# A change to a kernel

A Trainium2 kernel in raw Bass. Each change is traced through the code before it is run; then its result is given, and at the end why.

## The inputs

From the reference program:

~~~python
kernel_name = 'mk_adj_resnorm_d2_adj_r2_572398'
_drawn_inputs = setup_inputs
def setup_inputs(seed: int=0):
    np.random.seed(seed)
    _w = jnp.asarray
    def _rec_inputs():
        import jax
        import jax.numpy as jnp
        _gk = jax.random.key(seed)
        x = -0.0002928 + 1 * jax.random.normal(jax.random.fold_in(_gk, 1), (4096, 256), jnp.float32)
        _a = jax.random.bernoulli(jax.random.fold_in(_gk, 2), 0.000488281, (4096, 4096))
        _a = jnp.logical_or(_a, jnp.eye(4096, dtype=bool))
        _af = _a.astype(jnp.float32)
        _af = _af * jax.random.uniform(jax.random.fold_in(_gk, 3), (4096, 4096), jnp.float32, 0.05, 1)
        adj = _af
        return (x, adj)
    x, adj = _rec_inputs()
    def _L0_gnn_setup():
        import jax, jax.numpy as jnp
        import numpy as np
        N = 4096
        IN_F = 256
        OUT_F = 256
        key = jax.random.key(seed)
        k1, k2, k3, k4 = jax.random.split(key, 4)
        input = jax.random.normal(k1, (N, IN_F), dtype=jnp.float32)
        adj = jax.random.uniform(k2, (N, N), dtype=jnp.float32)
        W = jax.random.normal(k3, (OUT_F, IN_F), dtype=jnp.float32) / np.sqrt(IN_F)
        b = jax.random.normal(k4, (OUT_F,), dtype=jnp.float32) * 0.01
        return {'input': input, 'adj': adj, 'W': W, 'b': b}
    _L0_gnn_all = _L0_gnn_setup()
    _L0_gnn_in = {k: v for k, v in _L0_gnn_all.items() if k in ('W', 'b')}
    del _L0_gnn_all
    def _L1_gnn_setup():
        import jax, jax.numpy as jnp
        import numpy as np
        EPS = 1e-08
        key = jax.random.key(seed)
        k1, k2, k3, k4 = jax.random.split(key, 4)
        N, IN, OUT = (4096, 256, 256)
        x = jax.random.normal(k1, (N, IN), dtype=jnp.float32)
        adj = jax.random.uniform(k2, (N, N), dtype=jnp.float32)
        W = jax.random.normal(k3, (OUT, IN), dtype=jnp.float32) * (1.0 / np.sqrt(IN))
        b = jax.random.normal(k4, (OUT,), dtype=jnp.float32) * 0.01
        return {'x': x, 'adj': adj, 'W': W, 'b': b}
    _L1_gnn_all = _L1_gnn_setup()
    _L1_gnn_in = {k: v for k, v in _L1_gnn_all.items() if k in ('W', 'b')}
    del _L1_gnn_all
    return {'x': x, 'adj': adj, 'L0_gnn_W': _L0_gnn_in['W'], 'L0_gnn_b': _L0_gnn_in['b'], 'L1_gnn_W': _L1_gnn_in['W'], 'L1_gnn_b': _L1_gnn_in['b']}
def setup_inputs(seed=0):
    import zlib
    import numpy as np
    out = dict(_drawn_inputs(seed))
    spreads = {}
    factors = {'L0_gnn_b': 6.01, 'L1_gnn_b': 8.0}
    for name, (base, spread) in spreads.items():
        noise = np.random.default_rng([zlib.crc32(name.encode()), seed]).standard_normal(out[name].shape)
        drawn = base * np.exp(spread * noise) if base else spread * noise
        out[name] = jnp.asarray(drawn.astype(out[name].dtype))
    for name, factor in factors.items():
        out[name] = (out[name] * factor).astype(out[name].dtype)
    return out
~~~

## The kernel

This version passes the check below. Parts that the changes do not touch are left out, as marked.

~~~python
from contextlib import ExitStack
import concourse.bass as bass
from concourse import mybir
F32 = mybir.dt.float32
F32R = mybir.dt.float32r
ALU = mybir.AluOpType
ACT = mybir.ActivationFunctionType
P = 128
N = 4096
F = 256
LAYERS = 2
FH = F // P
WIDE = 512
ROWS = N // WIDE
IB = WIDE // P
JB = 4
CH = N // P // JB
RAW = 4
SPLIT = 2
LN_EPS = 1e-5
DEG_EPS = 1e-8
EARLY = 3
WARM = 9
SQUARE = 32
PART = WIDE // 2
QUADS = P // SQUARE
assert SPLIT <= EARLY < RAW and CH % RAW == 0 and CH % SPLIT == 0 and IB == JB
def same(g, n):
    return isinstance(g, int) and g == n
def graph_layers(nc, x, adj_t, w_t, biases, deg_turned, out):
    out_v = out.rearrange("(r b p) f -> r p b f", p=P, b=IB)
    with ExitStack() as ctx:
        def sb(name, shape, dt=F32):
            return ctx.enter_context(nc.sbuf_tensor(name, shape, dt))
        def psum(name, shape):
            return ctx.enter_context(nc.psum_tensor(name, shape, F32))
        def sem(name):
            return ctx.enter_context(nc.semaphore(name))
# ... lines 39 to 44 left out
        deg_acc = sb("deg_acc", [P, JB * WIDE])
# ... lines 46 to 48 left out
        w_hi = sb("w_hi", [P, LAYERS, FH * F], F32R)
        w_lo = sb("w_lo", [P, LAYERS, FH * F], F32R)
        bias = sb("bias", [P, LAYERS, F])
        summed = sb("summed", [P, IB, F])
        done = sb("done", [P, IB, F])
        w_raw = done[:, :, :].rearrange("p (l h) o -> p l (h o)", l=LAYERS)
        deg_quad = sb("deg_quad", [P, QUADS, IB])
        deg_four = sb("deg_four", [P, QUADS, IB])
        deg = sb("deg", [P, IB])
        eps = sb("eps", [P, 2])
        stats = sb("stats", [P, IB, 6])
        mean_var = sb("mean_var", [P, IB, 2])
        root = sb("root", [P, 2, IB])
        rstd = sb("rstd", [P, IB])
        shift = sb("shift", [P, IB])
        dis = sb("dis", [P, N // P])
        gathered = psum("gathered", [P, 2, FH * WIDE])
        lin = psum("lin", [P, IB, F])
        raw_loaded = [sem(f"raw_loaded{s}") for s in range(RAW)]
# ... lines 68 to 70 left out
        w_loaded = sem("w_loaded")
# ... lines 72 to 74 left out
        lo_ready = sem("lo_ready")
# ... lines 76 to 84 left out
        w_hi_ready = sem("w_hi_ready")
        w_lo_ready = sem("w_lo_ready")
        constants_ready = sem("constants_ready")
        deg_added = sem("deg_added")
        deg_folded = sem("deg_folded")
        deg_part_ready = sem("deg_part_ready")
        deg_quad_ready = sem("deg_quad_ready")
        deg_stored = sem("deg_stored")
        deg_returned = sem("deg_returned")
        deg_ready = sem("deg_ready")
        gath_hi_ready = sem("gath_hi_ready")
        gath_lo_ready = sem("gath_lo_ready")
# ... lines 97 to 115 left out
        block_done = sem("block_done")
        last_done = sem("last_done")
        last_lin = [lin[:, 0, :], lin[:, 2, :], gathered[:, 0, 0:F], gathered[:, 0, WIDE:WIDE + F]]
        parts = [(0, 0), (0, 1), (1, 0), (1, 1)]
        def part(i, h):
            return slice(h * WIDE + i * PART, h * WIDE + (i + 1) * PART)
        def half(t, s, h, n):
            return t[:, s, h * n:(h + 1) * n]
        def piece_ready(engine, of_pieces, of_chunks, q):
            if q % JB < JB - 1:
                engine.wait_ge(of_pieces, q - q // JB + 1)
            else:
                engine.wait_ge(of_chunks, q // JB + 1)
        with nc.Block() as block:
            @block.sync
            def _(sp):
                def load_chunk(g, row, k):
                    sp.dma_start(raw[:, k % RAW, :].rearrange("p (j i) -> p j i", j=JB),
                                 adj_t[row, k]).then_inc(raw_loaded[k % RAW], 16)
                def return_degrees(g):
                    sp.wait_ge(deg_quad_ready, g + 1)
                    sp.dma_start(deg_turned, deg_quad[:, :, :]).then_inc(deg_stored, 16)
                    sp.wait_ge(deg_stored, 16 * (g + 1))
                    for m in range(QUADS):
                        sp.dma_start(deg_four[m * SQUARE:(m + 1) * SQUARE, :, :],
                                     deg_turned[:, m, :].rearrange("(q r) b -> r q b", q=QUADS)
                                     ).then_inc(deg_returned, 16)
                def load_row_layer0(g):
                    for k in range(CH):
                        before = k - RAW
                        if before >= 1:
                            sp.wait_ge(deg_added, (CH - 1) * g + before)
                        elif before == 0:
                            sp.wait_ge(deg_added, (CH - 1) * g + 1)
                        else:
                            sp.wait_ge(deg_added, (CH - 1) * (g - 1) + before + CH)
                        load_chunk(g, g, k)
                        if k == RAW - 1:
                            return_degrees(g - 1)
                def load_row_layer1(g, store):
                    for k in range(CH):
                        sp.wait_ge(lo_ready, CH * g + k - RAW + 1)
                        load_chunk(g, g - ROWS, k)
                        if store and k == 1:
                            store_row(g - 2)
                def store_row(g):
                    sp.wait_ge(rows_done, g + 1)
                    sp.dma_start(out_v[g - ROWS], done[:, :, :]).then_inc(out_stored, 16)
                def load_piece(q):
                    k, j = divmod(q, JB)
                    sp.dma_start(half(raw, k, j, WIDE), adj_t[0, k, :, j, :]).then_inc(piece_loaded[q], 16)
                load_piece(0)
                sp.dma_start(rows[:, 1, :], x[:, 1, :]).then_inc(x_first_loaded[1], 16)
                load_piece(1)
                sp.dma_start(rows[:, 2:JB, :], x[:, 2:JB, :]).then_inc(x_loaded[0], 16)
                load_piece(2)
                load_piece(3)
                for k in range(1, CH):
                    blocks = slice(k * JB, (k + 1) * JB)
                    sp.dma_start(rows[:, blocks, :], x[:, blocks, :]).then_inc(x_loaded[k], 16)
                    if k < EARLY:
                        for q in range(k * JB, (k + 1) * JB):
                            load_piece(q)
                        continue
                    if k >= RAW:
                        sp.wait_ge(deg_added, max(k - RAW, 1))
                    load_chunk(0, 0, k)
                    if k == 5:
                        sp.dma_start(w_raw, w_t.rearrange("l p h o -> p l (h o)")).then_inc(w_loaded, 16)
                        sp.dma_start(bias[:, :, :], biases.partition_broadcast(P)).then_inc(bias_loaded, 16)
                with sp.Fori(1, ROWS) as g:
                    load_row_layer0(g)
                for k in range(CH):
                    if k < RAW:
                        sp.wait_ge(deg_added, (CH - 1) * (ROWS - 1) + k - RAW + CH)
                    else:
                        sp.wait_ge(lo_ready, CH * ROWS + k - RAW + 1)
                    load_chunk(ROWS, 0, k)
                    if k == RAW - 1:
                        return_degrees(ROWS - 1)
                load_row_layer1(ROWS + 1, store=False)
                with sp.Fori(ROWS + 2, 2 * ROWS) as g:
                    load_row_layer1(g, store=True)
                store_row(2 * ROWS - 2)
                for b in range(2):
                    sp.wait_ge(block_done, b + 1)
                    sp.dma_start(out_v[ROWS - 1, :, b, :], done[:, b, :]).then_inc(out_stored, 16)
                sp.wait_ge(last_done, 1)
                sp.dma_start(out_v[ROWS - 1, :, 3, :], done[:, 3, :]).then_inc(out_stored, 16)
                sp.wait_ge(out_stored, 16 * (ROWS - 1 + IB))
            @block.scalar
            def _(act):
                def split_chunk(g, k):
                    act.wait_ge(raw_loaded[k % RAW], 16 * (CH // RAW * g + k // RAW + (k % RAW >= EARLY)))
                    if not (isinstance(g, int) and CH * g + k < SPLIT):
                        act.wait_ge(hi_used, CH * g + k - SPLIT + 1)
                        act.wait_ge(lo_ready, CH * g + k - SPLIT + 1)
                    nc.scalar.copy(adj_hi[:, k % SPLIT, :], raw[:, k % RAW, :]).then_inc(hi_ready, 1)
                def split_gathered(g):
                    act.wait_ge(chunk_used, CH * (g + 1))
                    if not same(g, 0):
                        act.wait_ge(lin_ready, IB * g)
                    nc.scalar.copy(gath_hi[:, :], gathered[:, g % 2, :]).then_inc(gath_hi_ready, 1)
                def normalise(g, row, layer):
                    act.wait_ge(shift_ready, g + 1)
                    if layer == 1 and not same(g, ROWS):
                        act.wait_ge(out_stored, 16 * (g - ROWS))
                    for b in range(IB):
                        into = rows[:, row * IB + b, :] if layer == 0 else done[:, b, :]
                        last = nc.scalar.activation(into, summed[:, b, :], ACT.Identity,
                                                    bias=shift[:, b:b + 1], scale=rstd[:, b:b + 1])
                    last.then_inc(rows_done, 1)
                def roots(g, layer):
                    act.wait_ge(row_moments, IB * (g + 1))
                    if layer == 0:
                        nc.scalar.activation(root[:, 1, :], deg[:, :], ACT.Sqrt, bias=eps[:, 1:2])
                    nc.scalar.activation(root[:, 0, :], mean_var[:, :, 1], ACT.Sqrt,
                                         bias=eps[:, 0:1]).then_inc(root_ready, 1)
                def row(g, layer, first=False):
                    at_roots, at_normalise = (7, 7) if first else (5, 6)
                    for k in range(CH):
                        if k == 1:
                            split_gathered(g - 1)
                        split_chunk(g, k)
                        if k == at_roots:
                            roots(g - 1, layer)
                        if k == at_normalise:
                            normalise(g - 1, g - 1 - layer * ROWS, layer)
                def split_w(layer):
                    nc.scalar.copy(w_hi[:, layer, :], w_raw[:, layer, :]).then_inc(w_hi_ready, 1)
                act.dma_start(rows[:, 0, :], x[:, 0, :]).then_inc(x_first_loaded[0], 16)
                for q in range(EARLY * JB):
                    k, j = divmod(q, JB)
                    if q > 0:
                        if q < 2:
                            act.wait_ge(x_first_loaded[q], 16)
                        else:
                            act.wait_ge(x_loaded[k], 16)
                        feat = nc.scalar.copy(feat_hi[:, q, :], rows[:, q, :])
                    act.wait_ge(piece_loaded[q], 16)
                    if k >= SPLIT and j == 0:
                        act.wait_ge(hi_used, k - SPLIT + 1)
                        act.wait_ge(lo_ready, k - SPLIT + 1)
                    adjacency = nc.scalar.copy(half(adj_hi, k % SPLIT, j, WIDE), half(raw, k, j, WIDE))
                    if j < JB - 1:
# ... lines 261 to 264 left out
                for k in range(EARLY, CH):
                    act.wait_ge(x_loaded[k], 16)
                    blocks = slice(k * JB, (k + 1) * JB)
                    nc.scalar.copy(feat_hi[:, blocks, :], rows[:, blocks, :]).then_inc(feat_hi_ready, 1)
                    split_chunk(0, k)
                    if k == 6:
                        act.wait_ge(w_loaded, 16)
                        split_w(0)
                act.wait_ge(constants_ready, 1)
                row(1, 0, first=True)
                with act.Fori(2, ROWS) as g:
                    row(g, 0)
                for k in range(CH):
                    if k == 1:
                        split_gathered(ROWS - 1)
                    if k == 7:
                        normalise(ROWS - 1, ROWS - 1, 0)
                    act.wait_ge(rows_done, k + 1)
                    act.wait_ge(chunk_used, CH * (ROWS - 1) + k + 1)
                    for j in range(k * JB, (k + 1) * JB):
                        last = nc.scalar.activation(feat_hi[:, j, :], rows[:, j, :], ACT.Copy,
                                                    scale=dis[:, j:j + 1])
                    last.then_inc(feat_hi_ready, 1)
                    split_chunk(ROWS, k)
                    if k == 2:
                        split_w(1)
                    if k == 6:
                        roots(ROWS - 1, 0)
                row(ROWS + 1, 1)
                with act.Fori(ROWS + 2, 2 * ROWS) as g:
                    row(g, 1)
                g = 2 * ROWS - 1
                act.wait_ge(lin_ready, IB * g)
                def split_part(q):
                    act.wait_ge(part_summed, q + 1)
                    nc.scalar.copy(gath_hi[:, part(*parts[q])],
                                   gathered[:, g % 2, part(*parts[q])]).then_inc(part_hi_ready, 1)
                def end_root_of(b):
                    act.wait_ge(end_moments, b + 1)
                    nc.scalar.activation(root[:, 0, b:b + 1], mean_var[:, b, 1:2], ACT.Sqrt,
                                         bias=eps[:, 0:1]).then_inc(end_root, 1)
                def end_normalise(b):
                    act.wait_ge(end_shift, b + 1)
                    nc.scalar.activation(done[:, b, :], summed[:, b, :], ACT.Identity,
                                         bias=shift[:, b:b + 1], scale=rstd[:, b:b + 1]).then_inc(block_done, 1)
                split_part(0)
                split_part(1)
                split_part(2)
                act.wait_ge(out_stored, 16 * (ROWS - 1))
                end_root_of(0)
                split_part(3)
# ... lines 316 to 320 left out
                end_normalise(2)
                act.wait_ge(block_done, 3)
                act.dma_start(out_v[ROWS - 1, :, 2, :], done[:, 2, :]).then_inc(out_stored, 16)
            @block.vector
            def _(dve):
                def split_chunk(g, k):
                    dve.wait_ge(hi_ready, CH * g + k + 1)
                    if not (isinstance(g, int) and CH * g + k < SPLIT):
                        dve.wait_ge(chunk_used, CH * g + k - SPLIT + 1)
                    nc.vector.tensor_tensor(adj_lo[:, k % SPLIT, :], raw[:, k % RAW, :],
                                            adj_hi[:, k % SPLIT, :].bitcast(F32),
                                            ALU.subtract).then_inc(lo_ready, 1)
                def add_degrees(g, k):
                    if k == 1:
                        if not same(g, 0):
                            dve.wait_ge(deg_part_ready, g)
                        nc.vector.tensor_tensor(deg_acc[:, :], raw[:, 0, :], raw[:, 1, :],
                                                ALU.add).then_inc(deg_added, 1)
                    elif k > 1:
                        dve.wait_ge(deg_added, (CH - 1) * g + k - 1)
                        nc.vector.tensor_tensor(deg_acc[:, :], deg_acc[:, :], raw[:, k % RAW, :],
                                                ALU.add).then_inc(deg_added, 1)
                def fold_degrees(g):
                    dve.wait_ge(deg_added, (CH - 1) * (g + 1))
                    nc.vector.tensor_tensor(deg_acc[:, 0:2 * WIDE], deg_acc[:, 0:2 * WIDE],
                                            deg_acc[:, 2 * WIDE:4 * WIDE], ALU.add).then_inc(deg_folded, 1)
                    dve.wait_ge(deg_folded, g + 1)
                    if not same(g, 0):
                        dve.wait_ge(deg_quad_ready, g)
                    nc.vector.tensor_tensor(deg_part[:, :], deg_acc[:, 0:WIDE],
                                            deg_acc[:, WIDE:2 * WIDE], ALU.add).then_inc(deg_part_ready, 1)
                def turn_degrees(g):
                    dve.wait_ge(deg_part_ready, g + 1)
                    if not same(g, 0):
                        dve.wait_ge(deg_ready, g)
                    nc.vector.tensor_reduce(deg_quad[:, :, :].rearrange("p m b -> p b m"),
                                            deg_part[:, :].rearrange("p (b m s) -> p b m s", b=IB, m=QUADS),
                                            mybir.AxisListType.X, ALU.add,
                                            apply_transpose=True).then_inc(deg_quad_ready, 1)
                def sum_degrees(g):
                    dve.wait_ge(deg_returned, 16 * QUADS * (g + 1))
                    if not same(g, 0):
                        dve.wait_ge(root_ready, g)
                    nc.vector.tensor_reduce(deg[:, :], deg_four[:, :, :].rearrange("p q b -> p b q"),
                                            mybir.AxisListType.X, ALU.add).then_inc(deg_ready, 1)
                def split_gathered(g):
                    dve.wait_ge(gath_hi_ready, g + 1)
                    nc.vector.tensor_tensor(gath_lo[:, :], gathered[:, g % 2, :], gath_hi[:, :].bitcast(F32),
                                            ALU.subtract).then_inc(gath_lo_ready, 1)
                def sum_rows(g, row, layer, blocks):
                    if blocks[0] == 0 and not same(g, 0):
                        dve.wait_ge(rows_done, g)
                    if blocks[0] == 0 and layer == 0:
                        dve.wait_ge(deg_ready, g + 1)
                    for b in blocks:
                        dve.wait_ge(lin_ready, IB * g + b + 2 - b % 2)
                        if layer == 0:
                            nc.vector.scalar_tensor_tensor(
                                summed[:, b, :], bias[:, 0, :], deg[:, b:b + 1], lin[:, b, :],
                                ALU.mult, ALU.add).then_inc(lin_read, 1)
                        else:
                            nc.vector.scalar_tensor_tensor(
                                summed[:, b, :], lin[:, b, :], dis[:, bass.ds(row * IB + b, 1)],
                                rows[:, row * IB + b, :], ALU.mult, ALU.add).then_inc(lin_read, 1)
                    for b in blocks:
                        dve.wait_ge(lin_read, IB * g + b + 1)
                        other = rows[:, row * IB + b, :] if layer == 0 else bias[:, 1, :]
                        nc.vector.tensor_tensor(summed[:, b, :], summed[:, b, :], other,
                                                ALU.add).then_inc(row_summed, 1)
                    for b in blocks:
                        dve.wait_ge(row_summed, IB * g + b + 1)
                        nc.vector.bn_stats(stats[:, b, :], summed[:, b, :]).then_inc(row_stats, 1)
                def stats_written(g):
                    dve.wait_ge(row_stats, IB * (g + 1))
                def moments(g):
                    for b in range(IB):
                        nc.vector.bn_aggr(mean_var[:, b, :], stats[:, b, :]).then_inc(row_moments, 1)
                def scales(g, row, layer):
                    dve.wait_ge(root_ready, g + 1)
                    if layer == 0:
                        nc.vector.reciprocal(dis[:, bass.ds(row * IB, IB)], root[:, 1, :])
                    nc.vector.reciprocal(rstd[:, :], root[:, 0, :]).then_inc(rstd_ready, 1)
                    dve.wait_ge(rstd_ready, g + 1)
                    nc.vector.scalar_tensor_tensor(shift[:, :], mean_var[:, :, 0], -1.0, rstd[:, :],
                                                   ALU.mult, ALU.mult).then_inc(shift_ready, 1)
                def row(g, layer, features=False, first=False):
                    degrees = layer == 0
                    behind = features or first
                    sums, at_moments, at_scales = (2, 3), 4, 5
                    if first:
                        sums, at_moments, at_scales = (3, 5), 6, 7
                    elif features:
                        sums, at_moments, at_scales = (3, 4), 5, 6
                    for k in range(CH):
                        if features:
                            split_features(k)
                        if k == at_moments:
                            stats_written(g - 1)
                        split_chunk(g, k)
                        if k == 0 and degrees and not behind:
                            add_degrees(g - 1, CH - 1)
                            fold_degrees(g - 1)
                            turn_degrees(g - 1)
                        if k == 0:
                            split_gathered(g - 1)
                        if k == 0 and first:
                            add_degrees(g - 1, CH - 2)
                        if k == 1 and behind:
                            add_degrees(g - 1, CH - 1)
                            fold_degrees(g - 1)
                            turn_degrees(g - 1)
                        if k == at_scales:
                            scales(g - 1, g - 1 - layer * ROWS, layer)
                        if k > 0 and degrees and not features:
                            add_degrees(g, k - 1)
                        if k == sums[0]:
                            if degrees:
                                sum_degrees(g - 1)
                            sum_rows(g - 1, g - 1 - layer * ROWS, layer, range(0, IB // 2))
                        if k == sums[1]:
                            sum_rows(g - 1, g - 1 - layer * ROWS, layer, range(IB // 2, IB))
                        if k == at_moments:
                            moments(g - 1)
                def split_features(k):
                    dve.wait_ge(feat_hi_ready, CH + k + 1)
                    for j in range(k * JB, (k + 1) * JB):
                        last = nc.vector.scalar_tensor_tensor(
                            feat_lo[:, j, :], rows[:, j, :], dis[:, j:j + 1], feat_hi[:, j, :].bitcast(F32),
                            ALU.mult, ALU.subtract)
                    last.then_inc(feat_lo_ready, 1)
                nc.vector.memset(gath_lo[:, 0:WIDE].bitcast(F32), 1.0).then_inc(warm_ready, 1)
                nc.vector.memset(eps[:, 0:1], LN_EPS)
                nc.vector.memset(eps[:, 1:2], DEG_EPS).then_inc(constants_ready, 1)
# ... lines 454 to 456 left out
                for q in range(EARLY * JB):
# ... lines 458 to 466 left out
                    adjacency = nc.vector.tensor_tensor(half(adj_lo, k % SPLIT, j, WIDE), half(raw, k, j, WIDE),
                                                        half(adj_hi, k % SPLIT, j, WIDE).bitcast(F32), ALU.subtract)
                    feat.then_inc(piece_feat_lo_ready if j < JB - 1 else feat_lo_ready, 1)
                    adjacency.then_inc(piece_lo_ready if j < JB - 1 else lo_ready, 1)
                def split_w(layer):
                    dve.wait_ge(w_hi_ready, layer + 1)
                    nc.vector.tensor_tensor(w_lo[:, layer, :], w_raw[:, layer, :], w_hi[:, layer, :].bitcast(F32),
                                            ALU.subtract).then_inc(w_lo_ready, 1)
                def split_x(k):
                    blocks = slice(k * JB, (k + 1) * JB)
                    dve.wait_ge(feat_hi_ready, k + 1)
                    nc.vector.tensor_tensor(feat_lo[:, blocks, :], rows[:, blocks, :],
                                            feat_hi[:, blocks, :].bitcast(F32),
                                            ALU.subtract).then_inc(feat_lo_ready, 1)
                added_with = {3: 2, 5: 3, 6: 4}
                add_degrees(0, 1)
                split_x(EARLY)
                for k in range(EARLY, CH):
                    split_chunk(0, k)
                    if k in added_with:
                        add_degrees(0, added_with[k])
                    if k < CH - 1:
                        split_x(k + 1)
                add_degrees(0, CH - 3)
                split_w(0)
                dve.wait_ge(bias_loaded, 16)
                row(1, 0, first=True)
                with dve.Fori(2, ROWS) as g:
                    row(g, 0)
                row(ROWS, 0, features=True)
                split_w(1)
                row(ROWS + 1, 1)
# ... lines 499 to 505 left out
                def split_part(q):
                    dve.wait_ge(part_hi_ready, q + 1)
                    nc.vector.tensor_tensor(gath_lo[:, part(*parts[q])], gathered[:, g % 2, part(*parts[q])],
                                            gath_hi[:, part(*parts[q])].bitcast(F32),
                                            ALU.subtract).then_inc(part_lo_ready, 1)
                def end_sum(b):
                    dve.wait_ge(lin_ready, IB * g + b + 1)
                    nc.vector.scalar_tensor_tensor(
                        summed[:, b, :], last_lin[b], dis[:, N // P - IB + b:N // P - IB + b + 1],
                        rows[:, N // P - IB + b, :], ALU.mult, ALU.add).then_inc(end_summed, 1)
                def end_stats_of(b):
                    dve.wait_ge(end_summed, b + 1)
                    nc.vector.bn_stats(stats[:, b, :], summed[:, b, :]).then_inc(end_stats, 1)
                def end_moments_of(b):
                    dve.wait_ge(end_stats, b + 1)
                    nc.vector.bn_aggr(mean_var[:, b, :], stats[:, b, :]).then_inc(end_moments, 1)
                def end_rstd_of(b):
                    dve.wait_ge(end_root, b + 1)
                    nc.vector.reciprocal(rstd[:, b:b + 1], root[:, 0, b:b + 1]).then_inc(end_rstd, 1)
                def end_shift_of(b):
                    dve.wait_ge(end_rstd, b + 1)
                    nc.vector.scalar_tensor_tensor(shift[:, b:b + 1], mean_var[:, b, 0:1], -1.0,
                                                   rstd[:, b:b + 1], ALU.mult, ALU.mult).then_inc(end_shift, 1)
# ... lines 529 to 554 left out
                dve.wait_ge(end_shift, 4)
                nc.vector.tensor_scalar(done[:, 3, :], summed[:, 3, :], rstd[:, 3:4], shift[:, 3:4],
                                        ALU.mult, ALU.add).then_inc(last_done, 1)
            @block.tensor
            def _(pe):
                def product(parity, h, k, j, feat, adjacency, start=False, stop=False):
                    return nc.tensor.matmul(half(gathered, parity, h, WIDE), half(feat, k * JB + j, h, P),
                                            half(adjacency, k % SPLIT, j, WIDE), start=start, stop=stop)
                def chunk(g, parity, k):
                    pe.wait_ge(hi_ready, CH * g + k + 1)
# ... lines 565 to 574 left out
                    last.then_inc(hi_used, 1)
                    pe.wait_ge(lo_ready, CH * g + k + 1)
                    for j in range(JB):
                        for h in range(FH):
                            last = product(parity, h, k, j, feat_hi, adj_lo, stop=(k == CH - 1 and j == JB - 1))
                    last.then_inc(chunk_used, 1)
                def linear_half(b, h, layer, into):
                    columns = slice(h * WIDE + b * P, h * WIDE + (b + 1) * P)
                    for gath, w in ((gath_hi, w_hi), (gath_hi, w_lo), (gath_lo, w_hi)):
                        last = nc.tensor.matmul(into, gath[:, columns], half(w, layer, h, F),
                                                start=(h == 0 and gath is gath_hi and w is w_hi),
                                                stop=(h == FH - 1 and gath is gath_lo))
                    return last
                def linear(g, layer, into):
                    for b in range(IB):
                        for h in range(FH):
                            last = linear_half(b, h, layer, into[b])
                        last.then_inc(lin_ready, 1)
                def finish(g, layer):
                    if same(g, 0):
                        pe.wait_ge(w_lo_ready, 1)
                    else:
                        pe.wait_ge(lin_read, IB * g)
                    pe.wait_ge(gath_hi_ready, g + 1)
                    pe.wait_ge(gath_lo_ready, g + 1)
                    linear(g, layer, [lin[:, b, :] for b in range(IB)])
                def row(g, parity, layer):
                    chunk(g, parity, 0)
                    finish(g - 1, layer)
                    for k in range(1, CH):
                        chunk(g, parity, k)
# ... lines 606 to 638 left out
                pe.wait_ge(hi_ready, CH * (g + 1))
                pe.wait_ge(lo_ready, CH * (g + 1))
                def product_part(q):
                    i, h = parts[q]
                    slot = (CH - 1) % SPLIT
                    for j in range(JB):
                        columns = slice(j * WIDE + i * PART, j * WIDE + (i + 1) * PART)
                        for feat, adjacency in ((feat_lo, adj_hi), (feat_hi, adj_hi), (feat_hi, adj_lo)):
                            last = nc.tensor.matmul(gathered[:, 1, part(i, h)],
                                                    half(feat, (CH - 1) * JB + j, h, P),
                                                    adjacency[:, slot, columns], start=False,
                                                    stop=(j == JB - 1 and adjacency is adj_lo),
                                                    skip_group_check=(i == 1))
                    last.then_inc(part_summed, 1)
# ... lines 653 to 669 left out
def kernel(x, adj, L0_gnn_W, L0_gnn_b, L1_gnn_W, L1_gnn_b):
    import numpy as np
    import concourse.bacc as bacc
    from concourse.bass_utils import run_bass_kernel_spmd
    adj_t = np.ascontiguousarray(
        np.asarray(adj).reshape(ROWS, WIDE, CH, JB, P).transpose(0, 2, 4, 3, 1))
    w_t = np.ascontiguousarray(np.stack(
        [np.asarray(w).T.reshape(FH, P, F).transpose(1, 0, 2) for w in (L0_gnn_W, L1_gnn_W)]))
    arrays = {
        "x": np.ascontiguousarray(np.asarray(x).reshape(N // P, P, F).transpose(1, 0, 2)), "adj_t": adj_t, "w_t": w_t,
        "biases": np.stack([np.asarray(L0_gnn_b), np.asarray(L1_gnn_b)]),
    }
    nc = bacc.Bacc("TRN2", target_bir_lowering=False, num_devices=1)
    args = [nc.dram_tensor(n, a.shape, mybir.dt.from_np(a.dtype), kind="ExternalInput").ap()
            for n, a in arrays.items()]
    deg_turned = nc.dram_tensor("deg_turned", (P, QUADS, IB), F32, kind="Internal").ap()
    out = nc.dram_tensor("out", (N, F), F32, kind="ExternalOutput").ap()
# ... lines 687 to 690 left out
~~~

## The check

Each version is built for the chip and then run in the instruction-level simulator with its race detector on. The run must end, and the outputs must be finite and agree with the reference within bounds. A version can fail by a data race, a semaphore race, a deadlock, NaN or inf, wrong values, a read of memory that it has not written, or a refusal by the build. The simulator fills memory that was never written with NaN and refuses most reads of bytes that still belong to an earlier tile. The race detector takes semaphore waits and drains, with what follows from them, as order. Queue order serves between TensorE's matmuls and transposes, except in the row-tile case below; on another engine it does not order a compute instruction's write after an earlier compute instruction's read, whatever the distance. It also counts as data races, when nothing orders them, two engines on one PSUM bank and 32-partition quadrant, reads included; two matmuls from different row tiles of one tiling mode into one bank and quadrant; and two Pool instructions in which different Q7 cores both read or both write the same 16 partitions, the cores being counted from each operand's start partition. A wait on an engine's compute instruction covers its earlier compute instructions. Most reads of SBUF or PSUM bytes last written under another tensor's name are refused, padding included.

## Change 1, to the kernel above

~~~diff
--- before.py
+++ after.py
@@ -20,14 +20,17 @@
 LN_EPS = 1e-5
 DEG_EPS = 1e-8
 EARLY = 3
+GATE = 4
 WARM = 9
 SQUARE = 32
 PART = WIDE // 2
 QUADS = P // SQUARE
+STRIP = N // QUADS
+STRIPS = IB * QUADS
 assert SPLIT <= EARLY < RAW and CH % RAW == 0 and CH % SPLIT == 0 and IB == JB
 def same(g, n):
     return isinstance(g, int) and g == n
-def graph_layers(nc, x, adj_t, w_t, biases, deg_turned, out):
+def graph_layers(nc, x, adj_t, adj_first, w_t, biases, deg_turned, out):
     out_v = out.rearrange("(r b p) f -> r p b f", p=P, b=IB)
     with ExitStack() as ctx:
         def sb(name, shape, dt=F32):
@@ -54,6 +57,8 @@
         w_raw = done[:, :, :].rearrange("p (l h) o -> p l (h o)", l=LAYERS)
         deg_quad = sb("deg_quad", [P, QUADS, IB])
         deg_four = sb("deg_four", [P, QUADS, IB])
+        deg_cols = sb("deg_cols", [P, QUADS, IB])
+        strip_raw = sb("strip_raw", [P, 2, STRIP])
         deg = sb("deg", [P, IB])
         eps = sb("eps", [P, 2])
         stats = sb("stats", [P, IB, 6])
@@ -85,6 +90,8 @@
         w_hi_ready = sem("w_hi_ready")
         w_lo_ready = sem("w_lo_ready")
         constants_ready = sem("constants_ready")
+        strip_loaded = [sem(f"strip_loaded{d}") for d in range(STRIPS)]
+        strip_summed = sem("strip_summed")
         deg_added = sem("deg_added")
         deg_folded = sem("deg_folded")
         deg_part_ready = sem("deg_part_ready")
@@ -116,6 +123,10 @@
         block_done = sem("block_done")
         last_done = sem("last_done")
         last_lin = [lin[:, 0, :], lin[:, 2, :], gathered[:, 0, 0:F], gathered[:, 0, WIDE:WIDE + F]]
+        strip_at = [0, 1, 2, 3, 4] + [(d - 5) % 3 for d in range(5, STRIPS)]
+        def strip(d):
+            return (strip_raw[:, 0, :], strip_raw[:, 1, :], summed[:, :, :].rearrange("p b f -> p (b f)"),
+                    deg_acc[:, 0:STRIP], deg_acc[:, STRIP:2 * STRIP])[strip_at[d]]
         parts = [(0, 0), (0, 1), (1, 0), (1, 1)]
         def part(i, h):
             return slice(h * WIDE + i * PART, h * WIDE + (i + 1) * PART)
@@ -133,24 +144,23 @@
                     sp.dma_start(raw[:, k % RAW, :].rearrange("p (j i) -> p j i", j=JB),
                                  adj_t[row, k]).then_inc(raw_loaded[k % RAW], 16)
                 def return_degrees(g):
-                    sp.wait_ge(deg_quad_ready, g + 1)
+                    sp.wait_ge(deg_quad_ready, g)
                     sp.dma_start(deg_turned, deg_quad[:, :, :]).then_inc(deg_stored, 16)
-                    sp.wait_ge(deg_stored, 16 * (g + 1))
+                    sp.wait_ge(deg_stored, 16 * g)
                     for m in range(QUADS):
                         sp.dma_start(deg_four[m * SQUARE:(m + 1) * SQUARE, :, :],
                                      deg_turned[:, m, :].rearrange("(q r) b -> r q b", q=QUADS)
                                      ).then_inc(deg_returned, 16)
                 def load_row_layer0(g):
                     for k in range(CH):
-                        before = k - RAW
-                        if before >= 1:
-                            sp.wait_ge(deg_added, (CH - 1) * g + before)
-                        elif before == 0:
-                            sp.wait_ge(deg_added, (CH - 1) * g + 1)
+                        if k >= RAW:
+                            sp.wait_ge(deg_added, (CH - 1) * (g - 1) + max(k - RAW, 1))
+                        elif same(g, 1):
+                            sp.wait_ge(lo_ready, CH + k - RAW + 1)
                         else:
-                            sp.wait_ge(deg_added, (CH - 1) * (g - 1) + before + CH)
+                            sp.wait_ge(deg_added, (CH - 1) * (g - 2) + k - RAW + CH)
                         load_chunk(g, g, k)
-                        if k == RAW - 1:
+                        if k == RAW - 1 and not same(g, 1):
                             return_degrees(g - 1)
                 def load_row_layer1(g, store):
                     for k in range(CH):
@@ -178,16 +188,17 @@
                             load_piece(q)
                         continue
                     if k >= RAW:
-                        sp.wait_ge(deg_added, max(k - RAW, 1))
+                        sp.wait_ge(lo_ready, k - RAW + 1)
                     load_chunk(0, 0, k)
-                    if k == 5:
+                    if k == CH - 1:
                         sp.dma_start(w_raw, w_t.rearrange("l p h o -> p l (h o)")).then_inc(w_loaded, 16)
                         sp.dma_start(bias[:, :, :], biases.partition_broadcast(P)).then_inc(bias_loaded, 16)
-                with sp.Fori(1, ROWS) as g:
+                load_row_layer0(1)
+                with sp.Fori(2, ROWS) as g:
                     load_row_layer0(g)
                 for k in range(CH):
                     if k < RAW:
-                        sp.wait_ge(deg_added, (CH - 1) * (ROWS - 1) + k - RAW + CH)
+                        sp.wait_ge(deg_added, (CH - 1) * (ROWS - 2) + k - RAW + CH)
                     else:
                         sp.wait_ge(lo_ready, CH * ROWS + k - RAW + 1)
                     load_chunk(ROWS, 0, k)
@@ -231,12 +242,20 @@
                         nc.scalar.activation(root[:, 1, :], deg[:, :], ACT.Sqrt, bias=eps[:, 1:2])
                     nc.scalar.activation(root[:, 0, :], mean_var[:, :, 1], ACT.Sqrt,
                                          bias=eps[:, 0:1]).then_inc(root_ready, 1)
+                def sum_strips(strips):
+                    for d in strips:
+                        act.wait_ge(strip_loaded[d], 16)
+                        nc.scalar.activation(strip(d), strip(d), ACT.Copy,
+                                             accum_out=deg_cols[:, d % QUADS, d // QUADS:d // QUADS + 1]
+                                             ).then_inc(strip_summed, 1)
                 def row(g, layer, first=False):
                     at_roots, at_normalise = (7, 7) if first else (5, 6)
                     for k in range(CH):
                         if k == 1:
                             split_gathered(g - 1)
                         split_chunk(g, k)
+                        if first and k < 5:
+                            sum_strips(range(6 + 2 * k, 8 + 2 * k))
                         if k == at_roots:
                             roots(g - 1, layer)
                         if k == at_normalise:
@@ -267,9 +286,13 @@
                     blocks = slice(k * JB, (k + 1) * JB)
                     nc.scalar.copy(feat_hi[:, blocks, :], rows[:, blocks, :]).then_inc(feat_hi_ready, 1)
                     split_chunk(0, k)
+                    if k == 5:
+                        sum_strips([0])
                     if k == 6:
-                        act.wait_ge(w_loaded, 16)
-                        split_w(0)
+                        sum_strips([1, 2])
+                act.wait_ge(w_loaded, 16)
+                split_w(0)
+                sum_strips([3, 4, 5])
                 act.wait_ge(constants_ready, 1)
                 row(1, 0, first=True)
                 with act.Fori(2, ROWS) as g:
@@ -277,8 +300,6 @@
                 for k in range(CH):
                     if k == 1:
                         split_gathered(ROWS - 1)
-                    if k == 7:
-                        normalise(ROWS - 1, ROWS - 1, 0)
                     act.wait_ge(rows_done, k + 1)
                     act.wait_ge(chunk_used, CH * (ROWS - 1) + k + 1)
                     for j in range(k * JB, (k + 1) * JB):
@@ -288,8 +309,10 @@
                     split_chunk(ROWS, k)
                     if k == 2:
                         split_w(1)
+                    if k == 5:
+                        roots(ROWS - 1, 0)
                     if k == 6:
-                        roots(ROWS - 1, 0)
+                        normalise(ROWS - 1, ROWS - 1, 0)
                 row(ROWS + 1, 1)
                 with act.Fori(ROWS + 2, 2 * ROWS) as g:
                     row(g, 1)
@@ -332,36 +355,40 @@
                                             ALU.subtract).then_inc(lo_ready, 1)
                 def add_degrees(g, k):
                     if k == 1:
-                        if not same(g, 0):
-                            dve.wait_ge(deg_part_ready, g)
+                        if same(g, 1):
+                            dve.wait_ge(strip_summed, 5)
+                        else:
+                            dve.wait_ge(deg_part_ready, g - 1)
                         nc.vector.tensor_tensor(deg_acc[:, :], raw[:, 0, :], raw[:, 1, :],
                                                 ALU.add).then_inc(deg_added, 1)
                     elif k > 1:
-                        dve.wait_ge(deg_added, (CH - 1) * g + k - 1)
+                        dve.wait_ge(deg_added, (CH - 1) * (g - 1) + k - 1)
                         nc.vector.tensor_tensor(deg_acc[:, :], deg_acc[:, :], raw[:, k % RAW, :],
                                                 ALU.add).then_inc(deg_added, 1)
                 def fold_degrees(g):
-                    dve.wait_ge(deg_added, (CH - 1) * (g + 1))
+                    dve.wait_ge(deg_added, (CH - 1) * g)
                     nc.vector.tensor_tensor(deg_acc[:, 0:2 * WIDE], deg_acc[:, 0:2 * WIDE],
                                             deg_acc[:, 2 * WIDE:4 * WIDE], ALU.add).then_inc(deg_folded, 1)
-                    dve.wait_ge(deg_folded, g + 1)
-                    if not same(g, 0):
-                        dve.wait_ge(deg_quad_ready, g)
+                    dve.wait_ge(deg_folded, g)
+                    if not same(g, 1):
+                        dve.wait_ge(deg_quad_ready, g - 1)
                     nc.vector.tensor_tensor(deg_part[:, :], deg_acc[:, 0:WIDE],
                                             deg_acc[:, WIDE:2 * WIDE], ALU.add).then_inc(deg_part_ready, 1)
                 def turn_degrees(g):
-                    dve.wait_ge(deg_part_ready, g + 1)
-                    if not same(g, 0):
-                        dve.wait_ge(deg_ready, g)
+                    dve.wait_ge(deg_part_ready, g)
+                    dve.wait_ge(deg_ready, g)
                     nc.vector.tensor_reduce(deg_quad[:, :, :].rearrange("p m b -> p b m"),
                                             deg_part[:, :].rearrange("p (b m s) -> p b m s", b=IB, m=QUADS),
                                             mybir.AxisListType.X, ALU.add,
                                             apply_transpose=True).then_inc(deg_quad_ready, 1)
                 def sum_degrees(g):
-                    dve.wait_ge(deg_returned, 16 * QUADS * (g + 1))
-                    if not same(g, 0):
+                    parts = deg_cols if same(g, 0) else deg_four
+                    if same(g, 0):
+                        dve.wait_ge(strip_summed, STRIPS)
+                    else:
+                        dve.wait_ge(deg_returned, 16 * QUADS * g)
                         dve.wait_ge(root_ready, g)
-                    nc.vector.tensor_reduce(deg[:, :], deg_four[:, :, :].rearrange("p q b -> p b q"),
+                    nc.vector.tensor_reduce(deg[:, :], parts[:, :, :].rearrange("p q b -> p b q"),
                                             mybir.AxisListType.X, ALU.add).then_inc(deg_ready, 1)
                 def split_gathered(g):
                     dve.wait_ge(gath_hi_ready, g + 1)
@@ -404,43 +431,38 @@
                     nc.vector.scalar_tensor_tensor(shift[:, :], mean_var[:, :, 0], -1.0, rstd[:, :],
                                                    ALU.mult, ALU.mult).then_inc(shift_ready, 1)
                 def row(g, layer, features=False, first=False):
-                    degrees = layer == 0
-                    behind = features or first
-                    sums, at_moments, at_scales = (2, 3), 4, 5
-                    if first:
-                        sums, at_moments, at_scales = (3, 5), 6, 7
-                    elif features:
-                        sums, at_moments, at_scales = (3, 4), 5, 6
+                    degrees = layer == 0 and not first
+                    sums, at_moments, at_scales = ((5, 6), 7, 7) if first else ((2, 3), 4, 5)
                     for k in range(CH):
                         if features:
                             split_features(k)
                         if k == at_moments:
                             stats_written(g - 1)
                         split_chunk(g, k)
-                        if k == 0 and degrees and not behind:
+                        if k == 0 and degrees and not features:
                             add_degrees(g - 1, CH - 1)
                             fold_degrees(g - 1)
                             turn_degrees(g - 1)
                         if k == 0:
                             split_gathered(g - 1)
-                        if k == 0 and first:
-                            add_degrees(g - 1, CH - 2)
-                        if k == 1 and behind:
+                        if k == 0 and features:
                             add_degrees(g - 1, CH - 1)
                             fold_degrees(g - 1)
                             turn_degrees(g - 1)
-                        if k == at_scales:
-                            scales(g - 1, g - 1 - layer * ROWS, layer)
-                        if k > 0 and degrees and not features:
+                        if first and k == at_moments:
+                            moments(g - 1)
+                        if k > 0 and layer == 0 and not features:
                             add_degrees(g, k - 1)
                         if k == sums[0]:
-                            if degrees:
+                            if layer == 0:
                                 sum_degrees(g - 1)
                             sum_rows(g - 1, g - 1 - layer * ROWS, layer, range(0, IB // 2))
                         if k == sums[1]:
                             sum_rows(g - 1, g - 1 - layer * ROWS, layer, range(IB // 2, IB))
-                        if k == at_moments:
+                        if k == at_moments and not first:
                             moments(g - 1)
+                        if k == at_scales:
+                            scales(g - 1, g - 1 - layer * ROWS, layer)
                 def split_features(k):
                     dve.wait_ge(feat_hi_ready, CH + k + 1)
                     for j in range(k * JB, (k + 1) * JB):
@@ -478,16 +500,11 @@
                     nc.vector.tensor_tensor(feat_lo[:, blocks, :], rows[:, blocks, :],
                                             feat_hi[:, blocks, :].bitcast(F32),
                                             ALU.subtract).then_inc(feat_lo_ready, 1)
-                added_with = {3: 2, 5: 3, 6: 4}
-                add_degrees(0, 1)
                 split_x(EARLY)
                 for k in range(EARLY, CH):
                     split_chunk(0, k)
-                    if k in added_with:
-                        add_degrees(0, added_with[k])
                     if k < CH - 1:
                         split_x(k + 1)
-                add_degrees(0, CH - 3)
                 split_w(0)
                 dve.wait_ge(bias_loaded, 16)
                 row(1, 0, first=True)
@@ -673,10 +690,12 @@
     from concourse.bass_utils import run_bass_kernel_spmd
     adj_t = np.ascontiguousarray(
         np.asarray(adj).reshape(ROWS, WIDE, CH, JB, P).transpose(0, 2, 4, 3, 1))
+    adj_first = np.ascontiguousarray(
+        np.asarray(adj)[:WIDE].reshape(IB, P, QUADS, STRIP).transpose(0, 2, 1, 3)).reshape(STRIPS, P, STRIP)
     w_t = np.ascontiguousarray(np.stack(
         [np.asarray(w).T.reshape(FH, P, F).transpose(1, 0, 2) for w in (L0_gnn_W, L1_gnn_W)]))
     arrays = {
-        "x": np.ascontiguousarray(np.asarray(x).reshape(N // P, P, F).transpose(1, 0, 2)), "adj_t": adj_t, "w_t": w_t,
+        "x": np.ascontiguousarray(np.asarray(x).reshape(N // P, P, F).transpose(1, 0, 2)), "adj_t": adj_t, "adj_first": adj_first, "w_t": w_t,
         "biases": np.stack([np.asarray(L0_gnn_b), np.asarray(L1_gnn_b)]),
     }
     nc = bacc.Bacc("TRN2", target_bir_lowering=False, num_devices=1)
~~~

### Trace

1. The diff, hunk by hunk.
   - Constants: `GATE = 4`, `STRIP` = 4096/4 = 1024, `STRIPS` = 16; `graph_layers` gains the parameter `adj_first`.
   - SBUF: `deg_cols` [128, 4, 4] and `strip_raw` [128, 2, 1024].
   - Semaphores: sixteen `strip_loaded[d]` and one `strip_summed`.
   - Helpers: `strip_at` and `strip(d)`, giving views of `strip_raw`, `summed` and `deg_acc`.
   - Sync: `return_degrees` and `load_row_layer0` renumbered by one row; row 0 chunk loads wait on `lo_ready`; the weight load moves to k == 7; row 1 is peeled from the loop; the first chunks of row ROWS use a new count.
   - Scalar: `sum_strips` added, with calls at row 0 k = 5 and 6, after `split_w(0)`, and in `row(1, 0, first=True)` for k = 0..4; `split_w(0)` moves after the loop; in row 8 `roots` moves to k = 5 and `normalise` to k = 6.
   - Vector: degree functions renumbered; `sum_degrees(0)` reads `deg_cols`; the schedule of `row` changes; row 0 degree additions are removed.
   - Host: the array `adj_first` [16, 128, 1024] is built and put third in `arrays`.

2. Space. `strip_raw` adds 2*1024*4 = 8192 bytes per partition. The allocations of lines 39 to 44 and 46 to 48 are left out, but uses give their sizes: raw 32 KiB, adj_hi 16, adj_lo 16, rows 32, feat_hi 32, feat_lo 32, gath_hi 4, gath_lo 4, deg_part 2, which is 170 KiB. The printed ones are deg_acc 8, w_hi 4, w_lo 4, bias 2, summed 4, done 4: 26 KiB. With strip_raw the sum is 204 KiB = 208896 bytes. The small tensors are 3*64 + 16 + 8 + 96 + 32 + 32 + 16 + 16 + 128 = 536 bytes. The total of 209432 is under about 208 KiB, the usable figure that the Trainium skill's "SBUF — State Buffer" page gives. It fits on these sizes.

3. Host order. `arrays` now runs x, adj_t, adj_first, w_t, biases, and the signature `(nc, x, adj_t, adj_first, w_t, biases, deg_turned, out)` has the same order. The call to `graph_layers` is left out and unchanged; the positional order agrees if it expands `args`. The reshape of `np.asarray(adj)[:WIDE]` to (4, 128, 4, 1024), transposed to (block, quarter, row, column), gives strip d = 4*block + quarter. The accumulator column `deg_cols[:, d % 4, d // 4]` is quarter, block. That layout agrees with the [P, QUADS, IB] form that `sum_degrees` reduces over q.

4. Who writes the strips? `sum_strips` begins with `act.wait_ge(strip_loaded[d], 16)` and then reads `strip(d)`. The read needs bytes from `adj_first`. Every `+` line that names `strip_loaded` is the allocation `strip_loaded = [sem(...) for d in range(STRIPS)]` or that wait. Every `+` line that names `adj_first` is the signature or host code. No `+` line has a `dma_start` from `adj_first` and none has `.then_inc(strip_loaded[...], 16)`. `GATE` is defined and used nowhere in the printed code either.

5. Could a left-out line hold the load? The left-out lines carry no change, so they stand as in the version before, where the names `strip_loaded`, `strip` and `adj_first` did not exist. The hunk offsets confirm that no hunk is missing: +3, +5, +7, +11, +10, +11, +19, +23, +21, +23, +27, +22, +17, and the last hunk's header reads -673 +690, exactly 17. So the load and its increment are absent, not hidden.

6. The run up to that wait. Scalar handles q = 0..11 for chunks 0..2. Then k = 3 and 4 copy features and split chunks. At k = 5 it issues `split_chunk(0, 5)`, making `hi_ready` 6, and then `sum_strips([0])`. The wait is `strip_loaded[0] >= 16` with the value 0 and no increment in any engine's stream. Scalar stops there for good.

7. Consequences by engine.
   - Vector: `split_chunk(0, 6)` waits `hi_ready >= 7`; the value is 6, so `lo_ready` stays at 6. Even before it, `split_x(6)` waits `feat_hi_ready >= 7`, which stays at 6.
   - Tensor: the printed first line of `chunk(0, ..., 6)` waits `hi_ready >= 7`; it stops.
   - Sync: row 0 loads k = 4..7 wait `lo_ready >= 1..4` and pass. Row 1 waits `CH + k - RAW + 1`: 5 at k = 0, 6 at k = 1, 7 at k = 2. The third never comes.
   No other engine can release Scalar, since none carries an increment of `strip_loaded`.

8. Does something fail before the stall? Row 0 reloads of raw slot k % 4 wait `lo_ready >= k - 3`. The Vector subtraction for that chunk waited on `hi_ready`, which Scalar's copy raised, so both readers of the slot are done. The row 0 degree additions, which also read raw, are gone. The load of `w_raw` into `done` at k = 7 has no earlier user of `done`. No race opens there. `strip_raw` is never read, because the wait precedes the read; unwritten memory is therefore not reached.

9. The remaining places, briefly. Strips 0, 1 and 2, then 3, 4, 5, then 6..15 in row 1 make sixteen, matching `strip_summed >= STRIPS` in `sum_degrees(0)`. `add_degrees(1, 1)` waits `strip_summed >= 5`, which covers strips 3 and 4 in `deg_acc`. `summed` hosts strips 2, 7, 10 and 13, all covered by the wait for 16 before `sum_rows(0)`. For g = 2 in the loop, k = 0 waits `deg_added >= 7*0 + 4`, which belongs to row 1's chunk 4; the numbering is consistent. `return_degrees(1)` waits `deg_quad_ready >= 1`, the first turn. These suit a version with the loads present.

10. Weighing. Race and space checks close up to the stall. The certain failure, on every schedule, is Scalar's wait on `strip_loaded[0]`, a semaphore that nothing increments; Vector, Tensor and Sync then block behind it. The forecast is a hang.

Verdict before the run: it deadlocks (chance of passing: 2 in 100).

### Result

The version deadlocked.

~~~text
DeadlockException: Deadlock detected!
simulate(): machine quiescent with 9 timeline(s) still parked — deadlock:
  The program has branches, so an instruction said to be still to come may never run.
  Core 0: ACT is stuck at I-387 (Activation, kernel.py:248): strip_loaded0 (Sem143) is 0 and must be >= 16. Nothing found on this core adds to it.
  Core 0: PL is stuck at I-3668 (EventSemaphore): barrier_Pool_Activation_PE_DVE_SP_gather (Sem96) is 0 and must be >= 4. SP I-3665 (Drain, just after kernel.py:215) would add 1, but comes 96 instructions after I-89, where SP is stuck; 3 more instructions would add to it.
  Core 0: DVE is stuck at I-914 (TensorTensor, kernel.py:500): feat_hi_ready (Sem133) is 6 and must be >= 7. ACT I-389 (TensorCopy, kernel.py:287) would add 1, but comes 1 instruction after I-387, where ACT is stuck; 9 more instructions would add to it.
  Core 0: PE is stuck at I-1783 (EventSemaphore, just before kernel.py:578): hi_ready (Sem129) is 6 and must be >= 7. ACT I-393 (TensorCopy, kernel.py:224) would add 1, but comes 3 instructions after I-387, where ACT is stuck; 41 more instructions would add to it.
  Core 0: SP is stuck at I-89 (DMACopy, kernel.py:144): lo_ready (Sem130) is 6 and must be >= 7. DVE I-917 (TensorTensor, kernel.py:353) would add 1, but comes 2 instructions afte
~~~

## Trying a fix

Steps 4 and 6 found it: ACT is stuck at I-387 because strip_loaded0 is 0, must be >= 16, and nothing adds to it. All sixteen `adj_first` loads are missing. Issuing them from Scalar keeps each slot's reload behind its own sum and adds no cross-engine wait.

~~~diff
--- before.py
+++ after.py
@@ -243,4 +243,6 @@
                     nc.scalar.activation(root[:, 0, :], mean_var[:, :, 1], ACT.Sqrt,
                                          bias=eps[:, 0:1]).then_inc(root_ready, 1)
+                def load_strip(d):
+                    act.dma_start(strip(d), adj_first[d]).then_inc(strip_loaded[d], 16)
                 def sum_strips(strips):
                     for d in strips:
@@ -249,4 +251,8 @@
                                              accum_out=deg_cols[:, d % QUADS, d // QUADS:d // QUADS + 1]
                                              ).then_inc(strip_summed, 1)
+                        following = d + 5 if d < 3 else d + 3
+                        if d not in (3, 4) and following < STRIPS:
+                            act.wait_ge(strip_summed, d + 1)
+                            load_strip(following)
                 def row(g, layer, first=False):
                     at_roots, at_normalise = (7, 7) if first else (5, 6)
@@ -287,4 +293,7 @@
                     nc.scalar.copy(feat_hi[:, blocks, :], rows[:, blocks, :]).then_inc(feat_hi_ready, 1)
                     split_chunk(0, k)
+                    if k == GATE:
+                        for d in range(5):
+                            load_strip(d)
                     if k == 5:
                         sum_strips([0])
~~~

Strips 0 to 4 start at `GATE`. Sums 0, 1, 2 release 5, 6, 7, and sums 5 to 12 release 8 to 15, so each strip is loaded once, before its sum. `strip_summed >= d + 1` orders every overwrite after the in-place activation. No space is added. The remaining risk is a fault behind the hang: the first use of `accum_out`, or the renumbered degree waits. The counts recounted from the printed code agree. Chance of passing: 84 in 100.

The patched version passed the check.

The run confirms that the loads and increments end the hang, and that the layout, first use of `accum_out` and renumbered waits pass together (not run on a chip). The patch cures the fault and keeps all of change 1. At eleven reloads Scalar waits for its own sum before its later work. No hunk was tested alone.

## Why change 1 failed

The deciding rule, a wait needs increments that reach its value, comes from the code and the message. Before change 1 the row 0 degrees came from the `raw` chunks, whose loads carry `.then_inc(raw_loaded[k % RAW], 16)` or a piece's increment, so no strip had to be waited for. A chip would hang too (not run); the Trainium skill's "Debugging Trainium Hangs" lists unsatisfiable semaphore waits as a cause.

The trace in hindsight. Steps 4 to 6 decided it, and step 7 gave the values that the message later printed. Recounted, the 209432 bytes, the hunk offsets and the strip order agree. Step 2 inferred shapes from left-out allocations, step 3 left the call to `graph_layers` open, and step 5 inferred what the left-out lines hold. The message settles that nothing on the core adds to the semaphore. The patched version supports the fit in memory, the argument order and the counts of step 9 for the checker.

To carry over. When a change adds a semaphore array and a wait on it, find the instruction that increments each element and the load that fills the buffer, before checking the reuse counts; an added constant that no printed line uses, or an added input array that no printed instruction reads, hints that such a block is missing.
